# A change to a kernel

A Trainium2 kernel in raw Bass. Each change is traced through the code before it is run; then its result is given, and at the end why.

## The inputs

From the reference program:

~~~python
kernel_name = 'mk_seq_preln_d1_jaxref_r8_61decb'
_drawn_inputs = setup_inputs
def setup_inputs(seed: int=0):
    np.random.seed(seed)
    _w = jnp.asarray
    def _L0_attn_setup():
        import jax, jax.numpy as jnp
        import numpy as np
        import math
        NH, NKV, D = (32, 8, 128)
        def _alibi_slopes(n):
            cp2 = 2 ** math.floor(math.log2(n))
            base = 2.0 ** (-8.0 / cp2)
            slopes = base ** np.arange(1, cp2 + 1, dtype=np.float32)
            if cp2 != n:
                extra_base = 2.0 ** (-4.0 / cp2)
                extra = extra_base ** np.arange(1, 1 + 2 * (n - cp2), 2, dtype=np.float32)
                slopes = np.concatenate([slopes, extra])
            return slopes.astype(np.float32)
        key = jax.random.key(seed)
        k1, k2, k3 = jax.random.split(key, 3)
        B, S, H = (4, 128, 512)
        qkv_out = NH * D + 2 * NKV * D
        return {'hidden_states': jax.random.normal(k1, (B, S, H), jnp.float32) * 0.02, 'w_qkv': jax.random.normal(k2, (H, qkv_out), jnp.float32) * 0.02, 'w_o': jax.random.normal(k3, (NH * D, H), jnp.float32) * 0.02}
    _L0_attn_in = _L0_attn_setup()
    def _L0_ffn_setup():
        import jax, jax.numpy as jnp
        import numpy as np
        IN_F = 512
        OUT_F = 512
        N_CLUSTERS = 64
        THRESHOLD = 0.01
        TEMPERATURE = 0.1
        BATCH, SEQ = (4, 256)
        key = jax.random.key(seed)
        k1, k2, k3, k4, k5 = jax.random.split(key, 5)
        s = 1.0 / np.sqrt(IN_F)
        return {'input': jax.random.normal(k1, (BATCH, SEQ, IN_F), dtype=jnp.float32), 'weight': jax.random.normal(k2, (OUT_F, IN_F), dtype=jnp.float32) * s, 'bias': jax.random.uniform(k3, (OUT_F,), dtype=jnp.float32, minval=-s, maxval=s), 'centroids': jax.random.normal(k4, (N_CLUSTERS, IN_F), dtype=jnp.float32) * s, 'assignments': jax.random.randint(k5, (OUT_F,), 0, N_CLUSTERS, dtype=jnp.int32)}
    _L0_ffn_in = _L0_ffn_setup()
    _d = {'L0_attn_hidden_states': _L0_attn_in['hidden_states'], 'L0_attn_w_qkv': _L0_attn_in['w_qkv'], 'L0_attn_w_o': _L0_attn_in['w_o'], 'L0_ffn_weight': _L0_ffn_in['weight'], 'L0_ffn_bias': _L0_ffn_in['bias'], 'L0_ffn_centroids': _L0_ffn_in['centroids'], 'L0_ffn_assignments': _L0_ffn_in['assignments']}
    _x0 = _d['L0_attn_hidden_states']
    _d['L0_attn_hidden_states'] = jax.random.normal(jax.random.fold_in(jax.random.key(seed), 1), (8, 256, 512), dtype=_x0.dtype)
    del _x0
    return _d
def setup_inputs(seed=0):
    import zlib
    import numpy as np
    out = dict(_drawn_inputs(seed))
    spreads = {}
    factors = {'L0_ffn_bias': 3.354}
    for name, (base, spread) in spreads.items():
        noise = np.random.default_rng([zlib.crc32(name.encode()), seed]).standard_normal(out[name].shape)
        drawn = base * np.exp(spread * noise) if base else spread * noise
        out[name] = jnp.asarray(drawn.astype(out[name].dtype))
    for name, factor in factors.items():
        out[name] = (out[name] * factor).astype(out[name].dtype)
    return out
~~~

## The kernel

This version passes the check below. Parts that the changes do not touch are left out, as marked.

~~~python
from contextlib import ExitStack
import concourse.bass as bass
from concourse import mybir
ALU = mybir.AluOpType
ACT = mybir.ActivationFunctionType
F32 = mybir.dt.float32
F32R = mybir.dt.float32r
BF16 = mybir.dt.bfloat16
I32 = mybir.dt.int32
AX_X = mybir.AxisListType.X
P = 128
BATCH, SEQ, HID = 8, 256, 512
NH, NKV, D = 32, 8, 128
HPG = NH // NKV
TOK = BATCH * SEQ
# ... lines 16 to 18 left out
QUADS = TOK // UT
TPQ = UT // P
UNITS = NKV * QUADS
# ... lines 22 to 26 left out
CLUSTERS = 64
# ... lines 28 to 37 left out
STEPS = 7
# ... lines 39 to 44 left out
COMBINED = 14
# ... lines 46 to 48 left out
STEP_PARTS = 2 * STEPS
W_PARTS = 2 * STEPS
def build(nc, x_in, w_qkv, w_o, w_ffn, b_ffn, cents, assign, out):
    ctx = ExitStack()
    with ctx:
        def sem(name):
            return ctx.enter_context(nc.semaphore(name))
# ... lines 56 to 72 left out
        xr = sb("xr", [P, STEPS, 2, 2, SEQ], F32R, att)
# ... lines 74 to 77 left out
        wt = sb("wt", [P, 3, WPAIRS, SEQ], F32, att)
# ... lines 79 to 88 left out
        whole = ExitStack()
        ring_whole = sb("ring_whole", [P, RING, 512], F32, whole)
        whole.close()
        ring = sb("ring", [P, RING, 512], F32R, att)
# ... lines 93 to 97 left out
        bias = sb("bias", [P, HPG, SEQ], F32, att)
        dist = sb("dist", [P, SEQ], F32, att)
# ... lines 100 to 112 left out
        xb_hi = sb("xb_hi", [P, NC, UT], F32R, ffn)
        xb_lo = sb("xb_lo", [P, NC, UT], F32R, ffn)
        wT_hi = sb("wT_hi", [P, NC, HID], F32R, ffn)
        wT_lo = sb("wT_lo", [P, NC, HID], F32R, ffn)
        selected = sb("selected", [P, TILES * HID], F32, ffn)
        cT = sb("cT", [P, NC, 2, CLUSTERS], F32R, ffn)
        bias_bc = sb("bias_bc", [P, HID], F32, ffn)
        quad_hits = sb("quad_hits", [P, QUADS * CLUSTERS], BF16, ffn)
        any_hit = sb("any_hit", [P, CLUSTERS], BF16, ffn)
        cluster_sel = sb("cluster_sel", [CLUSTERS, P], BF16, ffn)
        ffn.close()
        turned = nc.dram_tensor("turned", [CHUNKS, P, 512], F32, kind="Internal").ap()
        turned_v = nc.dram_tensor("turned_v", [P, UT], F32, kind="Internal").ap()
        xs = nc.dram_tensor("xs", [QUADS, P, STEPS * 4 * SEQ], F32, kind="Internal").ap()
        ps = ctx.enter_context(nc.psum_tensor("ps", [P, 8, 512], F32))
        PJ = (0, 1)
        TR = (2, 3)
        PV = (4, 5)
        SC = (6, 7)
        tile_loaded = [sem(f"tile_loaded{t}") for t in range(TPQ)]
        x_loaded = [None] + [sem(f"x_loaded{q}") for q in range(1, QUADS)]
        first_loaded = [sem(f"first_loaded{c}") for c in range(NC)]
        first_o_loaded = sem("first_o_loaded")
        w_loaded = [sem(f"w_loaded{c}") for c in range(NC)]
        o_loaded = [sem(f"o_loaded{h}") for h in range(HPG)]
        assign_loaded = sem("assign_loaded")
        wc_loaded = sem("wc_loaded")
        bias_loaded = sem("bias_loaded")
        x0_saved = sem("x0_saved")
        x_saved = sem("x_saved")
        x_back = [sem(f"x_back{part}") for part in range(3)]
        stored = sem("stored")
        pool_step = sem("pool_step")
        pool_marks = sem("pool_marks")
        ident_ready = sem("ident_ready")
        dist_sq = sem("dist_sq")
        wo_split = sem("wo_split")
        wo_ready = sem("wo_ready")
        w_lo_done = sem("w_lo_done")
        t_lo_done = sem("t_lo_done")
        qk_lo_done = sem("qk_lo_done")
        bias_ready = sem("bias_ready")
        ffn_consts = sem("ffn_consts")
        bias_scaled = sem("bias_scaled")
        late_scaled = sem("late_scaled")
        bias_added = sem("bias_added")
        ln_mm = sem("ln_mm")
        step_mm = sem("step_mm")
        pv_mm = sem("pv_mm")
        wo_mm = sem("wo_mm")
        s_mm = sem("s_mm")
        wT_mm = sem("wT_mm")
        logitT_mm = sem("logitT_mm")
        logit_mm = sem("logit_mm")
        dense_mm = sem("dense_mm")
        sel_mm = sem("sel_mm")
        w_hi_done = sem("w_hi_done")
        dist_sqrt = sem("dist_sqrt")
        std_ready = sem("std_ready")
        x_hi_done = sem("x_hi_done")
        ln_hi_done = sem("ln_hi_done")
        copied = sem("copied")
        qk_hi_done = sem("qk_hi_done")
        pT_hi_done = sem("pT_hi_done")
        oT_hi_done = sem("oT_hi_done")
        exp_done = sem("exp_done")
        v_hi_done = sem("v_hi_done")
# ... lines 180 to 185 stand in the diff
        t_sum = sem("t_sum")
        x_lo_done = sem("x_lo_done")
        combined = sem("combined")
        dist_ready = sem("dist_ready")
        var_ready = sem("var_ready")
        ln_step = sem("ln_step")
        ln_ready = sem("ln_ready")
        ln_lo_done = sem("ln_lo_done")
        ffn_step = sem("ffn_step")
        onehot_ready = sem("onehot_ready")
        p_turned = sem("p_turned")
        p_out = [sem(f"p_out{c}") for c in range(CHUNKS)]
        p_in = [sem(f"p_in{c}") for c in range(CHUNKS)]
        pT_lo_done = sem("pT_lo_done")
        oT_lo_done = sem("oT_lo_done")
        scores_biased = sem("scores_biased")
        lo_biased = sem("lo_biased")
        dve_marks = sem("dve_marks")
        rinv_done = sem("rinv_done")
        v_turned = sem("v_turned")
        v_out = sem("v_out")
        v_in = sem("v_in")
        v_lo_done = sem("v_lo_done")
        added = sem("added")
        wT_lo_done = sem("wT_lo_done")
        cl_max_done = sem("cl_max_done")
        hits_done = sem("hits_done")
        dense_out = sem("dense_out")
        any_ready = sem("any_ready")
        csel_ready = sem("csel_ready")
        final = sem("final")
        block = ctx.enter_context(nc.Block())
        LN_STEPS = 6
        FFN_STEPS = 4
        LAST = UNITS - 1
        WT_BANKS = (PV[0], TR[0], PV[1], TR[1], PJ[1])
        LOGIT_BANK = TR[0]
        MASK_BANK = PJ[1]
        STORES = ((0, 4), (4, 4), (8, 4), (12, 2), (14, 1), (15, 1))
        def bank_a(kv):
            return ps[:, TR[1], 0:SEQ] if kv else ps[:, PJ[0]:PJ[1] + 1, 0:SEQ]
        def bank_c(kv):
            return ps[:, TR[0], 0:SEQ] if kv else ps[:, SC[0]:SC[1] + 1, 0:SEQ]
        def pair_bank(n, a):
            if n % 2 and n < 6:
                return (SC[0], SC[1], TR[0])[a]
            return (PJ[0], PJ[1], TR[1])[a]
        def kept(buffer, kv):
            return wt[:, buffer, KV, :] if kv else wt[:, buffer, 0:KV, :]
        def q_part(part, f, b):
            return part[:, f::2, b * SEQ:(b + 1) * SEQ]
        def k_part(part, b):
            return kT[:, 2 * b:2 * b + 2, part, :]
        def tokens(ap):
            return ap.rearrange("p (t k) -> p t k", t=2)
        def x_blocks(L, second):
            if second:
                return ps[:, PV[0]:PV[1] + 1, :]
            return ps[:, SC[0]:SC[1] + 1, :] if L == 0 else ps[:, TR[0]:TR[1] + 1, :]
        def halves(view, k):
            return view[:, :, k * 2 * P:(k + 1) * 2 * P].rearrange("p h (c t) -> p h c t", c=2)
        def by_half(ap):
            return ap.rearrange("p c (h t) -> p h c t", h=2)
        def x_sum(L, t):
            if L == 0:
                return ring_whole[:, t, :].rearrange("p (c t) -> p c t", c=2)
            slot = {T1: 1, T2: 2, T3: 0, T4: 1, B12: 0}[t]
# ... lines 253 to 271 left out
        def raw_chunk(g, c):
            if isinstance(g, int) and g == 0:
                at = (QUADS - 1) * TPQ * HID
                return acc[:, at:at + QKV_W] if c == NC - 1 else raw[:, (0, 2, 1)[c], :]
# ... lines 276 to 278 left out
        def w_partial(g, c, s):
            return (first_sums if isinstance(g, int) and g == 0 and c == 1 else w_sums)[:, s, :, :]
# ... lines 281 to 288 left out
        def w_count(g, c, n):
            if isinstance(g, int) and g == 0:
# ... lines 291 to 293 left out
        def w_lo_count(g, n):
            if isinstance(g, int) and g == 0:
# ... lines 296 to 301 left out
        def out_bank(u, k):
            return PJ[1] if isinstance(u, int) and u == UNITS else (TR[0], TR[1], PJ[1], PJ[0])[k]
        FIRST_SC = (SC[0], SC[1], PJ[1], PJ[0], PJ[1], PJ[0], SC[0], SC[1])
        def is_first(u):
            return isinstance(u, int) and u == 0
# ... lines 307 to 310 left out
        def score_slices(i):
            b, qt, pair = i // 4, i // 2 % 2, i % 2
            heads = (2 * pair, 2 * pair + 1)
            if qt == 0:
                return b, qt, [(h, (h % 2) * SEQ, 0, h * P, 8 * b + h) for h in heads]
            return b, qt, [(h, (h % 2) * SEQ, 1 + pair, (h % 2) * SEQ, 8 * b + HPG + h) for h in heads]
        def chunk_blocks(c):
            b, part = c // 3, c % 3
            if part == 0:
                return b, 0, 0, [(0, h * P) for h in range(HPG)]
            kt = part - 1
            return b, 1, kt, [(1 + h // 2, (h % 2) * SEQ + kt * P) for h in range(HPG)]
# ... lines 323 to 327 left out
        def oT_view(part, k):
            return part[:, k % 3, :].rearrange("p (h i c) -> p h i c", i=P // BLK, h=HPG)
# ... lines 330 to 332 left out
        def _(sp):
# ... lines 334 to 339 left out
            def load_x(q):
                sp.dma_start(acc[:, q * TPQ * HID:(q + 1) * TPQ * HID].rearrange("p (t d) -> p t d", t=TPQ),
                             x_in[q * UT:(q + 1) * UT, :].rearrange("(t p) d -> p t d", p=P)).then_inc(x_loaded[q], 16)
# ... lines 343 to 350 left out
            load_x(1)
            flat = xr[:].bitcast(F32).rearrange("p n s c t -> p (n s c t)")
            for slot, n, count in ((0, 2, 2), (5, 1, 3), (2, 1, 4), (3, 1, 5), (4, 1, 6), (6, 1, 7)):
                sp.wait_ge(x_lo_done, count)
                at = slice(slot * 4 * SEQ, (slot + n) * 4 * SEQ)
                sp.dma_start(xs[0, :, at], flat[:, at]).then_inc(x0_saved, 16)
# ... lines 357 to 378 left out
            load_x(2)
            sp.wait_ge(onehot_ready, 1)
            sp.wait_ge(w_lo_done, W_PARTS)
            load_x(3)
            turn_half(0, 0)
            turn_half(0, 1)
            with sp.Fori(1, LAST) as v:
                turn_v(v)
                turn_half(v, 0)
                turn_half(v, 1)
            sp.wait_ge(step_mm, STEP_PARTS * UNITS)
            sp.dma_start(w_raw[:], w_ffn.rearrange("(t p) d -> p t d", p=P)).then_inc(wc_loaded, 16)
            sp.dma_start(c_raw[:], cents).then_inc(wc_loaded, 16)
            sp.dma_start(bias_bc[:], b_ffn.rearrange("(a n) -> a n", a=1).broadcast_to([P, HID])).then_inc(bias_loaded, 16)
            turn_v(LAST)
            turn_half(LAST, 0)
            turn_half(LAST, 1)
            for t, n in STORES:
                sp.wait_ge(final, t + n)
                sp.dma_start(out[t * P:(t + n) * P, :].rearrange("(t p) d -> p t d", p=P),
                             acc[:, t * HID:(t + n) * HID].rearrange("p (t d) -> p t d", t=n)).then_inc(stored, 16)
            sp.wait_ge(stored, 16 * len(STORES))
        @block.gpsimd
        def _(pool):
            pool.sem_inc(pT_lo_done, CHUNKS)
            pool.memset(ident[:], 0.0).then_inc(pool_step, 1)
            pool.memset(ones[:], 1.0).then_inc(ffn_consts, 1)
            pool.iota(cluster_id[:], [[0, 1]], base=0, channel_multiplier=1,
                      allow_small_or_imprecise_dtypes=True).then_inc(ffn_consts, 1)
            pool.iota(dist[:], [[-1, SEQ]], base=P, channel_multiplier=1,
                      allow_small_or_imprecise_dtypes=True).then_inc(pool_step, 1)
            pool.wait_ge(pool_step, 2)
            pool.affine_select(out=ident[:], in_=ident[:], compare_op=ALU.not_equal, fill=1.0, base=0,
                               pattern=[[-1, P]], channel_multiplier=1).then_inc(ident_ready, 1)
            pool.tensor_scalar(dist[:], dist[:], 1.0, None, ALU.max).then_inc(dist_sq, 1)
            pool.wait_ge(ident_ready, 1)
            pool.tensor_tensor(fold[:], ident[:, 0:CLUSTERS], ident[:, CLUSTERS:P], ALU.add).then_inc(ffn_consts, 1)
            def load_w(g, c):
                rows = w_qkv[c * P:(c + 1) * P, :]
                kv = rows[:, NH * D:].rearrange("p (a n) -> p a n", a=2)[:, :, bass.ds(g * D, D)]
                slot = raw_chunk(1, c)
                pool.dma_start(slot[:, 0:HPG * D], rows[:, bass.ds(g * (HPG * D), HPG * D)]).then_inc(w_loaded[c], 16)
                pool.dma_start(slot[:, HPG * D:QKV_W].rearrange("p (a n) -> p a n", a=2), kv).then_inc(w_loaded[c], 16)
            O_SLOT = (1, 2, 0, 1)
            def load_o(g, h):
                pool.dma_start(raw[:, O_SLOT[h], 0:HID], w_o[bass.ds(g * (HPG * D) + h * D, D), :]).then_inc(o_loaded[h], 16)
            def split_o(g, h):
                if isinstance(g, int) and g == 0:
                    pool.wait_ge(first_o_loaded, 16)
                    source = acc[:, rows(2, h, 1)]
                else:
                    pool.wait_ge(o_loaded[h], g * 16)
                    source = raw[:, O_SLOT[h], 0:HID]
                pool.sem_inc(pool_marks, 1)
                pool.tensor_scalar(wo_hi[:, h, :], source, 1.0, 1.0, ALU.mult, ALU.mult).then_inc(pool_step, 1)
                pool.wait_ge(pool_step, g * HPG + 2 + h + 1)
                pool.tensor_tensor(wo_lo[:, h, :], source, wo_hi[:, h, :].bitcast(F32), ALU.subtract).then_inc(wo_split, 1)
            def wo_done(g):
                pool.wait_ge(wo_split, g * HPG + HPG)
                pool.sem_inc(wo_ready, 1)
            def w_lo_part(g, c, n):
                pool.wait_ge(w_hi_done, w_count(g, c, n))
                pool.tensor_tensor(w_lo[:, n, c, :, :], w_source(g, c, n), w_hi[:, n, c, :, :].bitcast(F32),
                                   ALU.subtract).then_inc(w_lo_done, 1)
            def t_lo_part(L, i):
                t = X_ORDER[i]
                pool.wait_ge(x_hi_done, X_HIS * L + 4 + i + 1)
                pool.tensor_tensor(xr[:, X_SLOT[t], 1, :, :], x_sum(L, t), xr[:, X_SLOT[t], 0, :, :].bitcast(F32),
                                   ALU.subtract).then_inc(t_lo_done, 1)
            def save_x(L):
                flat = xr[:].bitcast(F32).rearrange("p n s c t -> p (n s c t)")
# ... lines 450 to 463 stand in the diff
                                   ALU.subtract).then_inc(qk_lo_done, 1)
            def q_lo(u, order, buffer, f, b):
                pool.wait_ge(qk_hi_done, u * 6 + order + 1)
                pool.tensor_tensor(q_part(qT_lo, f, b), kept(buffer, False), q_part(qT_hi, f, b).bitcast(F32),
                                   ALU.subtract).then_inc(qk_lo_done, 1)
            def pT_lo_part(u, c):
                pool.wait_ge(pT_hi_done, u * CHUNKS + c + 1)
                pool.tensor_tensor(ring_slot(c), whole_slot(c), pT_hi[:, c % 2, :].bitcast(F32),
                                   ALU.subtract).then_inc(pT_lo_done, 1)
            def v_lo_part(u):
                pool.wait_ge(v_hi_done, u + 1)
                pool.tensor_tensor(v_lo[:].rearrange("p t (a e) -> p a t e", a=P // BLK),
                                   vT[:].rearrange("p (a t e) -> p a t e", a=P // BLK, t=TPQ),
                                   v_hi[:].rearrange("p t (a e) -> p a t e", a=P // BLK).bitcast(F32),
                                   ALU.subtract).then_inc(v_lo_done, 1)
            def scale_bias(g):
                pool.wait_ge(scores_biased, g * (SCORE_BANKS * QUADS))
                pool.sem_inc(pool_marks, 1)
                pool.tensor_scalar(bias[:], bias[:], ALIBI_BASE ** HPG, 1.0, ALU.mult, ALU.mult).then_inc(bias_ready, 1)
            def body(g, k, prepare=False):
# ... lines 484 to 501 stand in the diff
                    scale_bias(g)
                pT_lo_part(u, 2)
                pT_lo_part(u, 3)
                q_lo(u, 2, FIRST, 1, 0)
                k_lo(u, 3, SECOND, 0)
                q_lo(u, 4, SECOND, 0, 0)
                if split_new:
                    split_o(g, 3)
                    wo_done(g)
# ... lines 511 to 517 stand in the diff
                        if n == 0:
                            pool.wait_ge(w_lo_done, g * W_PARTS + W_PARTS + 1)
                            pool.wait_ge(w_sum, g * 8 + 8 + 4)
                            load_w(g + 1, 3)
                if isinstance(u, int) and u < QUADS - 1:
                    for i in range(4):
                        t_lo_part(u + 1, i)
                    save_x(u + 1)
                v_lo_part(u)
                if prepare:
                    for c, n in LO_ORDER[5:]:
                        w_lo_part(g + 1, c, n)
                    pool.wait_ge(w_lo_done, g * W_PARTS + 2 * W_PARTS)
                    pool.wait_ge(w_sum, g * 8 + 16)
                    for h in range(3):
                        load_o(g + 1, h)
                if new_group:
                    pool.wait_ge(wo_mm, u * QTILES + QTILES)
                    split_o(g, 0)
                    pool.wait_ge(wo_split, g * HPG + 1)
                    load_o(g, 3)
                    split_o(g, 1)
                if k == 2 and not (isinstance(g, int) and g == NKV - 1):
                    pool.wait_ge(ln_mm, TPQ * QUADS)
                    for c in range(3):
                        load_w(g + 1, c)
            for n in range(STEPS):
                for c in range(2):
                    w_lo_part(0, c, n)
            k_lo(0, 0, FIRST, 1)
            q_lo(0, 1, FIRST, 0, 1)
            pool.wait_ge(dist_ready, 1)
            pool.affine_select(out=dist[:], in_=dist[:], compare_op=ALU.not_equal, fill=0.0, base=P,
                               pattern=[[-1, SEQ]], channel_multiplier=1).then_inc(dist_sq, 1)
            pool.wait_ge(dist_sq, 2)
            pool.affine_select(out=dist[:], in_=dist[:], compare_op=ALU.is_ge, fill=MASKED, base=P,
                               pattern=[[-1, SEQ]], channel_multiplier=1).then_inc(dist_sq, 1)
            pool.wait_ge(dist_sq, 3)
            q_lo(0, 2, FIRST, 1, 0)
            for h in range(HPG):
                i = pool.tensor_scalar(bias[:, h, :], dist[:], ALIBI_BASE ** (h + 1), 1.0, ALU.mult, ALU.mult)
                i.then_inc(dist_sq, 1)
            pool.wait_ge(dist_sq, 3 + HPG)
            pool.sem_inc(bias_ready, 1)
            k_lo(0, 3, SECOND, 0)
            q_lo(0, 4, SECOND, 0, 0)
            q_lo(0, 5, KEPT, 1, 1)
            for h in range(HPG):
                split_o(0, h)
            wo_done(0)
            for i in range(4):
                t_lo_part(1, i)
            save_x(1)
            v_lo_part(0)
            for k in range(1, QUADS):
                body(0, k, k == QUADS - 1)
            with pool.Fori(1, NKV - 1) as g:
                for k in range(QUADS):
                    body(g, k, k == QUADS - 1)
            for k in range(QUADS):
                body(NKV - 1, k)
            def with_bias(p, j):
                at = rows(p, j, 1)
                if p < 2:
                    pool.wait_ge(hits_done, p + 1)
                    pool.tensor_scalar(selected[:, at], bias_bc[:], selects(p)[:, j:j + 1], 1.0, ALU.mult,
                                       ALU.mult).then_inc(bias_scaled, 1)
                    pool.wait_ge(bias_scaled, p * TPQ + j + 1)
                else:
                    pool.wait_ge(late_scaled, (p - 2) * TPQ + j + 1)
                pool.tensor_tensor(selected[:, at], selected[:, at], acc[:, at], ALU.add).then_inc(bias_added, 1)
            u = UNITS
            pool.wait_ge(bias_loaded, 16)
            pT_lo_part(u, 0)
            pT_lo_part(u, 1)
            with_bias(0, 0)
            with_bias(0, 1)
            pT_lo_part(u, 2)
            pT_lo_part(u, 3)
            with_bias(0, 2)
            with_bias(0, 3)
            pT_lo_part(u, 4)
            pT_lo_part(u, 5)
            for p in range(1, QUADS):
                for j in range(TPQ):
                    with_bias(p, j)
        @block.scalar
        def _(act):
            act.sem_inc(pT_hi_done, CHUNKS)
            act.sem_inc(oT_hi_done, QTILES)
            act.sem_inc(cl_exp_done, 1)
            def ln_root(L):
                act.wait_ge(var_ready, L + 1)
                act.activation(rs[:, 1, :], rs[:, 0, :], ACT.Sqrt).then_inc(std_ready, 1)
            def x_hi_parts(L):
                if L == 1:
                    act.wait_ge(x0_saved, 6 * 16)
                elif L > 1:
                    act.wait_ge(x_saved, (L - 1) * 16)
                for h in range(2):
                    act.wait_ge(ln_mm, L * TPQ + h + 1)
                    act.activation(xr[:, 0:2, 0, :, h * P:(h + 1) * P],
                                   ps[:, ln_bank(L, 2 + h), :].rearrange("p (s c t) -> p s c t", s=2, c=2),
                                   ACT.Copy).then_inc(x_hi_done, 1)
                act.wait_ge(ln_mm, L * TPQ + TPQ)
                if L == 1:
                    act.wait_ge(w_lo_done, W_PARTS)
                elif L > 1:
                    act.wait_ge(t_lo_done, 4 * L - 4)
                act.activation(by_half(x_sum(L, B12)), halves(x_blocks(L, False), 0), ACT.Copy).then_inc(x_hi_done, 1)
                act.activation(by_half(xr[:, 5, 0, :, :]), halves(x_blocks(L, False), 1), ACT.Copy).then_inc(x_hi_done, 1)
            def t_hi_parts(L, first=0, end=4):
                for i in range(first, end):
                    t = X_ORDER[i]
                    act.wait_ge(t_sum, 4 * L + max(t, T2 if t == T1 else t) + 1)
                    act.activation(xr[:, X_SLOT[t], 0, :, :], x_sum(L, t), ACT.Copy).then_inc(x_hi_done, 1)
            def w_hi_part(g, c, n):
                if isinstance(g, int) and g == 0:
                    act.wait_ge(first_loaded[c if n == 0 else c + 2], 32)
                    if n > 1 and n < STEPS - 1:
                        act.wait_ge(w_sum, 4 * c + {S2: 2, S1: 2, S3: 3, S4: 4}[(S2, S1, S3, S4)[n - 2]])
                else:
                    act.wait_ge(step_mm, g * (STEP_PARTS * QUADS) - STEP_PARTS + 2 * n + 2)
                    if n == 0:
                        act.wait_ge(w_loaded[c], g * 32)
                    elif n == 1 or n == STEPS - 1:
                        act.wait_ge(w_loaded[c + 2], g * 32)
                    else:
                        act.wait_ge(w_sum, g * 8 + 4 * c + {S2: 2, S1: 2, S3: 3, S4: 4}[(S2, S1, S3, S4)[n - 2]])
                act.activation(w_hi[:, n, c, :, :], w_source(g, c, n), ACT.Copy).then_inc(w_hi_done, 1)
            def keep(u, kv):
                act.wait_ge(step_mm, u * STEP_PARTS + (1 if kv else 2))
                if not is_first(u):
# ... lines 651 to 656 stand in the diff
            def q_hi(u, done, buffer, f, b):
                act.wait_ge(combined, u * COMBINED + done)
                act.activation(q_part(qT_hi, f, b), kept(buffer, False), ACT.Copy).then_inc(qk_hi_done, 1)
            def pT_hi_part(u, c):
                act.wait_ge(pv_mm, u * CHUNKS + c - 1)
                act.wait_ge(p_in[c], u * 16)
                act.activation(pT_hi[:, c % 2, :], whole_slot(c), ACT.Copy).then_inc(pT_hi_done, 1)
            def oT_hi_part(u, k):
                act.wait_ge(pv_mm, u * CHUNKS + LAST_CHUNK[k] + 1)
                act.activation(oT_view(oT_hi, k), pv_view(k), ACT.Copy).then_inc(oT_hi_done, 1)
            def exps(u, i):
                b, qt, heads = score_slices(i)
                act.wait_ge(scores_biased, u * SCORE_BANKS + i + 1)
                for h, _, tile, col, n in heads:
                    s = prob[:, tile, col:col + (qt + 1) * P]
                    ins = act.activation(s, s, ACT.Exp, bias=negmax[:, n:n + 1], scale=-1.0, accum_out=rowsum[:, n:n + 1])
                ins.then_inc(exp_done, 1)
            def normalise(u, pair):
                act.wait_ge(rinv_done, u * PAIRS + pair + 1)
                for i in (2 * pair, 2 * pair + 1):
                    b, qt, heads = score_slices(i)
                    for h, _, tile, col, n in heads:
                        s = prob[:, tile, col:col + (qt + 1) * P]
                        ins = act.activation(s, s, ACT.Copy, scale=rinv[:, n:n + 1])
                ins.then_inc(probs_ready, 1)
            def v_hi_part(u):
                act.wait_ge(v_in, u * 16 + 16)
                act.wait_ge(pv_mm, u * CHUNKS + CHUNKS)
                act.activation(v_hi[:].rearrange("p t (a e) -> p a t e", a=P // BLK),
                               vT[:].rearrange("p (a t e) -> p a t e", a=P // BLK, t=TPQ), ACT.Copy).then_inc(v_hi_done, 1)
            def ln_hi(L, j):
                act.wait_ge(ln_mm, L * TPQ + j + 1)
                act.activation(ffn_x(L - QUADS)[0][:, :, j * P:(j + 1) * P],
                               ps[:, ln_bank(L, j), :].rearrange("p (c t) -> p c t", c=NC), ACT.Copy).then_inc(ln_hi_done, 1)
            def w_ffn_hi(t):
                act.wait_ge(wT_mm, t + 1)
                if t < NC:
                    act.activation(wT_hi[:, :, t * P:(t + 1) * P], ps[:, WT_BANKS[t], :].rearrange("p (c t) -> p c t", c=NC),
                                   ACT.Copy).then_inc(wT_hi_done, 1)
                else:
                    act.activation(cT[:, :, 0, :], ps[:, WT_BANKS[NC], 0:NC * CLUSTERS].rearrange("p (c n) -> p c n", c=NC),
                                   ACT.Copy).then_inc(wT_hi_done, 1)
            def copy_logits(p):
                act.wait_ge(v_lo_done, UNITS)
                act.wait_ge(logitT_mm, p + 1)
                act.activation(logitT[:], ps[:, LOGIT_BANK, :], ACT.Copy).then_inc(logitT_copied, 1)
            def cluster_exps(p):
                act.wait_ge(cl_max_done, p + 1)
                for j in range(TPQ):
                    at = slice(j * CLUSTERS, (j + 1) * CLUSTERS)
                    ins = act.activation(cl_exp[:, at], ps[:, LOGIT_BANK, at], ACT.Exp,
                                         bias=cl_bias[:, j:j + 1], scale=INV_TEMP, accum_out=cl_sum[:, j:j + 1])
                ins.then_inc(cl_exp_done, 1)
            def scaled_bias(p):
                act.wait_ge(hits_done, p + 1)
                for j in range(TPQ):
                    act.activation(selected[:, rows(p, j, 1)], bias_bc[:], ACT.Copy,
                                   scale=selects(p)[:, j:j + 1]).then_inc(late_scaled, 1)
            def body(g, k, prepare=False):
                u = g * QUADS + k
# ... lines 717 to 722 stand in the diff
                keep(u, True)
                if attn:
                    pT_hi_part(u, 0)
                    exps(u - 1, SCORE_BANKS - 2)
                keep(u, False)
                if attn:
# ... lines 729 to 740 stand in the diff
                if attn:
                    pT_hi_part(u, 3)
                q_hi(u, 9, FIRST, 1, 0)
                if last:
                    ln_root(4)
                k_hi(u, 11, SECOND, 0)
                q_hi(u, 12, SECOND, 0, 0)
                if attn:
# ... lines 749 to 754 stand in the diff
                    pT_hi_part(u, 5)
                exps(u, 0)
                if attn:
                    oT_hi_part(u, 3)
                if front:
                    x_hi_parts(u + 1)
                exps(u, 1)
                if front:
                    t_hi_parts(u + 1)
                v_hi_part(u)
                exps(u, 2)
                normalise(u, 0)
                if last:
                    for t in range(NC):
                        w_ffn_hi(t)
                exps(u, 3)
                normalise(u, 1)
                if prepare:
                    w_hi_part(g + 1, 1, 0)
                    w_hi_part(g + 1, 1, 1)
                exps(u, 4)
                exps(u, 5)
                normalise(u, 2)
                if prepare:
                    for n in range(2, STEPS):
                        w_hi_part(g + 1, 1, n)
                if last:
                    for j in range(TPQ):
                        ln_hi(4, j)
                    w_ffn_hi(NC)
            act.wait_ge(dist_sq, 1)
            act.activation(bias[:, 0, :], dist[:], ACT.Sqrt).then_inc(dist_sqrt, 1)
            ln_root(0)
            w_hi_part(0, 0, 0)
            w_hi_part(0, 1, 0)
            w_hi_part(0, 0, 1)
            w_hi_part(0, 1, 1)
            x_hi_parts(0)
            for n in (2, 3):
                for c in range(2):
                    w_hi_part(0, c, n)
            t_hi_parts(0, 0, 2)
            for n in (4, 5, 6):
                for c in range(2):
                    w_hi_part(0, c, n)
            t_hi_parts(0, 2, 4)
            for k in range(QUADS):
                body(0, k, k == QUADS - 1)
            with act.Fori(1, NKV - 1) as g:
                for k in range(QUADS):
                    body(g, k, k == QUADS - 1)
            for k in range(QUADS):
                body(NKV - 1, k)
            u = UNITS
            pT_hi_part(u, 0)
            exps(u - 1, 6)
            exps(u - 1, 7)
            normalise(u - 1, 3)
            pT_hi_part(u, 1)
            copy_logits(0)
            ln_root(5)
            cluster_exps(0)
            for j in range(TPQ):
                ln_hi(5, j)
            oT_hi_part(u, 0)
            pT_hi_part(u, 2)
            pT_hi_part(u, 3)
# ... lines 822 to 841 left out
        def _(dve):
# ... lines 843 to 847 left out
            dve.sem_inc(oT_lo_done, QTILES)
            dve.sem_inc(added, QTILES)
            def ln_stats_of(L, quad, j):
                ins = dve.bn_stats(stats[:, j, :], acc[:, rows(quad, j, 1)])
                if j == ln_order(L)[-1]:
                    ins.then_inc(ln_step, 1)
            def ln_var(L):
                dve.wait_ge(ln_step, L * LN_STEPS + 1)
                dve.sem_inc(dve_marks, 1)
# ... lines 857 to 873 left out
            def ln_apply(L, j, quad):
# ... lines 875 to 878 left out
                elif L >= QUADS:
                    dve.wait_ge(step_mm, STEP_PARTS * UNITS)
                dve.tensor_scalar(ln_tile(L, j), acc[:, rows(quad, j, 1)], meanvar[:, j, 0:1], rs[:, 5, j:j + 1],
                                  ALU.subtract, ALU.mult).then_inc(ln_ready, 1)
            def ln_lo(L, j):
                hi, lo = ffn_x(L - QUADS)
                at = slice(j * P, (j + 1) * P)
                dve.wait_ge(ln_hi_done, (L - QUADS) * TPQ + j + 1)
                dve.tensor_tensor(lo[:, :, at], ps[:, ln_bank(L, j), :].rearrange("p (c t) -> p c t", c=NC),
                                  hi[:, :, at].bitcast(F32), ALU.subtract).then_inc(ln_lo_done, 1)
            def x_lo_b1(L, h):
                dve.wait_ge(x_hi_done, X_HIS * L + h + 1)
                part = xr[:, 0:2, :, :, h * P:(h + 1) * P]
                dve.tensor_tensor(part[:, :, 1, :, :], ps[:, ln_bank(L, 2 + h), :].rearrange("p (s c t) -> p s c t", s=2, c=2),
                                  part[:, :, 0, :, :].bitcast(F32), ALU.subtract).then_inc(x_lo_done, 1)
            def x_lo_b2(L):
                dve.wait_ge(x_hi_done, X_HIS * L + 4)
                dve.tensor_tensor(by_half(xr[:, 5, 1, :, :]), halves(x_blocks(L, False), 1),
                                  by_half(xr[:, 5, 0, :, :]).bitcast(F32), ALU.subtract).then_inc(x_lo_done, 1)
            def x_sums(L, t):
                first, second = x_blocks(L, False), x_blocks(L, True)
# ... lines 900 to 907 left out
                in0, in1 = {T1: (by_half(x_sum(L, B12)), halves(second, 0)),
                            T2: (halves(first, 1), by_half(x_sum(L, T1))),
                            T3: (halves(first, 1), by_half(x_sum(L, B12))),
                            T4: (halves(second, 1), by_half(x_sum(L, T2)))}[t]
                dve.tensor_tensor(by_half(x_sum(L, t)), in0, in1, ALU.subtract).then_inc(t_sum, 1)
            def t_lo(i):
                t = X_ORDER[i]
                dve.wait_ge(x_hi_done, 4 + i + 1)
                dve.tensor_tensor(xr[:, X_SLOT[t], 1, :, :], x_sum(0, t), xr[:, X_SLOT[t], 0, :, :].bitcast(F32),
                                  ALU.subtract).then_inc(x_lo_done, 1)
            def w_partials(g, c):
                first = isinstance(g, int) and g == 0
                if first:
# ... lines 921 to 937 left out
            def combine(u, n, kv):
                part = 1 if kv else 2
                at = u * COMBINED
                dve.wait_ge(step_mm, u * STEP_PARTS + 2 * n + part)
                def add(into, other, banks):
                    dve.tensor_tensor(kept(into, kv), banks(kv), kept(other, kv), ALU.add).then_inc(combined, 1)
                if n == 1:
                    dve.wait_ge(copied, u * 2 + part)
# ... lines 946 to 950 left out
                elif n == 3:
                    dve.wait_ge(combined, at + 2 + part)
# ... lines 953 to 955 left out
                elif n == 4:
                    dve.wait_ge(combined, at + 4 + part)
                    dve.wait_ge(qk_lo_done, u * QK_LOS + part)
# ... lines 959 to 962 left out
                else:
                    dve.wait_ge(combined, at + (8 if kv else 10))
# ... lines 965 to 993 left out
            def add_out(u, quad, k):
                dve.wait_ge(wo_mm, u * QTILES + k + 1)
                at = rows(quad, k, 1)
                dve.tensor_tensor(acc[:, at], ps[:, out_bank(u, k), :], acc[:, at], ALU.add).then_inc(added, 1)
            def add_bias(u, group, i):
# ... lines 999 to 1004 left out
                if qt == 0:
                    h0, _, tile, col, _ = heads[0]
                    dve.tensor_tensor(prob[:, tile, col:col + 2 * P].rearrange("p (h k) -> p h k", h=2),
                                      ps[:, score_bank(u, i), :].rearrange("p (h s k) -> p h s k", h=2, s=2)[:, :, 1, :],
                                      bias[:, h0:h0 + 2, P:SEQ], ALU.add).then_inc(lo_biased, 1)
                    dve.wait_ge(lo_biased, u * 4 + 2 * b + i % 2 + 1)
                dve.sem_inc(dve_marks, 1)
# ... lines 1012 to 1017 left out
            def invert_sums(u, pair):
                dve.wait_ge(exp_done, u * SCORE_BANKS + 2 * pair + 2)
                at = slice(pair * HPG, (pair + 1) * HPG)
                dve.reciprocal(rinv[:, at], rowsum[:, at]).then_inc(rinv_done, 1)
# ... lines 1022 to 1037 left out
            def cluster_hits(p):
# ... lines 1039 to 1050 left out
                dve.sem_inc(hits_done, 1)
            def dense_part(p, j):
                n = p * TPQ + j
                at = rows(p, j, 1)
                dve.wait_ge(dense_mm, n + 1)
                dve.wait_ge(bias_added, n + 1)
                dve.scalar_tensor_tensor(selected[:, at], ps[:, dense_bank(n), :], selects(p)[:, j:j + 1], selected[:, at],
                                         ALU.mult, ALU.add).then_inc(dense_out, 1)
            def body(g, k, prepare=False):
                u = g * QUADS + k
                quad = (k + QUADS - 1) % QUADS
                attn = not is_first(u)
                front = isinstance(u, int) and u < QUADS - 1
                last = isinstance(u, int) and u == LAST
# ... lines 1065 to 1088 left out
                if last:
# ... lines 1090 to 1097 left out
                if last:
# ... lines 1099 to 1109 left out
                if attn:
                    oT_lo_part(u, 2)
                    add_out(u, quad, 0)
                add_bias(u, g, 0)
                add_bias(u, g, 1)
                if attn:
                    oT_lo_part(u, 3)
                    add_out(u, quad, 1)
# ... lines 1118 to 1124 left out
                if last:
# ... lines 1126 to 1132 left out
                if last:
                    for t in range(NC):
                        w_ffn_lo(t)
                if attn:
                    add_out(u, quad, 2)
# ... lines 1138 to 1141 left out
                if attn:
                    add_out(u, quad, 3)
                turn(u, 1)
                turn(u, 2)
                if last:
# ... lines 1147 to 1150 left out
                if not last:
# ... lines 1152 to 1193 left out
            def finish(t, n):
                at = slice(t * HID, (t + n) * HID)
                mask = ps[:, MASK_BANK, :].bitcast(I32).rearrange("p (a n) -> p a n", a=1).broadcast_to([P, n, HID])
                dve.wait_ge(dense_out, t + n)
                dve.copy_predicated(acc[:, at].rearrange("p (t n) -> p t n", t=n), mask,
                                    selected[:, at].rearrange("p (t n) -> p t n", t=n)).then_inc(final, n)
            def ln_begin(L, quad):
                for j in range(TPQ):
                    ln_stats_of(L, quad, j)
                ln_var(L)
            def ln_rest(L, quad):
                ln_scale(L)
                for j in range(TPQ):
                    ln_apply(L, j, quad)
# ... lines 1208 to 1267 left out
        def _(pe):
# ... lines 1269 to 1276 left out
            pe.sem_inc(pv_mm, CHUNKS)
            pe.sem_inc(wo_mm, QTILES)
# ... lines 1279 to 1289 left out
            def wait_operands(g, u, n):
# ... lines 1291 to 1293 left out
                elif isinstance(u, int) and u < QUADS:
# ... lines 1295 to 1299 left out
                elif n in (0, 2, 4):
                    pe.wait_ge(x_back[n // 2], u * 16 - 16 * (QUADS - 1))
            def wait_bank(u, n, a):
                kv = a == KV
                if n == 0:
                    if not is_first(u):
                        if u is not None and isinstance(u, int) and u == 1 and not kv:
# ... lines 1307 to 1319 left out
            def project_step(g, u, n):
                wait_operands(g, u, n)
                for m, a in enumerate((KV, 1, 0) if n == 0 else (KV, 0, 1)):
                    wait_bank(u, n, a)
                    terms = [((w_hi[:, n, c, a, :], w_lo[:, n, c, a, :]), (xr[:, n, 0, c, :], xr[:, n, 1, c, :]))
                             for c in range(2)]
                    ins = three_pass(ps[:, pair_bank(n, a), 0:SEQ], terms, True, True)
                    if m != 1:
                        ins.then_inc(step_mm, 1)
# ... lines 1329 to 1342 left out
            def scores(u, i):
# ... lines 1344 to 1349 left out
                for h, col, _, _, _ in heads:
                    q0 = b * SEQ + qt * P
                    q_hi, q_lo = qT_hi[:, h, q0:q0 + P], qT_lo[:, h, q0:q0 + P]
                    dst = ps[:, score_bank(u, i), col:col + SEQ]
# ... lines 1354 to 1382 left out
            def dense(p, j):
                at = slice(j * P, (j + 1) * P)
# ... lines 1385 to 1388 left out
                terms = [((x_hi[:, c, at], x_lo[:, c, at]), (wT_hi[:, c, :], wT_lo[:, c, :])) for c in range(NC)]
                three_pass(ps[:, dense_bank(n), :], terms, True, True).then_inc(dense_mm, 1)
            def body(g, k):
                u = g * QUADS + k
                attn = not is_first(u)
                front = isinstance(u, int) and u < QUADS - 1
                last = isinstance(u, int) and u == LAST
                for n in range(STEPS):
                    project_step(g, u, n)
                    if attn and n >= 3:
                        if n == 3:
                            pe.wait_ge(v_lo_done, u)
                            if isinstance(u, int) and u < QUADS:
# ... lines 1402 to 1428 left out
                if last:
# ... lines 1430 to 1439 left out
                if last:
# ... lines 1441 to 1520 left out
def kernel(**inputs):
# ... lines 1522 to 1535 left out
    return r.results[0]["out"].reshape(BATCH, SEQ, HID)
~~~

## The check

Each version is built for the chip and then run in the instruction-level simulator with its race detector on. The run must end, and the outputs must be finite and agree with the reference within bounds. A version can fail by a data race, a semaphore race, a deadlock, NaN or inf, wrong values, a read of memory that it has not written, or a refusal by the build. The simulator fills memory that was never written with NaN and refuses most reads of bytes that still belong to an earlier tile. The race detector takes semaphore waits and drains, with what follows from them, as order. Queue order serves between TensorE's matmuls and transposes, except in the row-tile case below; on another engine it does not order a compute instruction's write after an earlier compute instruction's read, whatever the distance. It also counts as data races, when nothing orders them, two engines on one PSUM bank and 32-partition quadrant, reads included; two matmuls from different row tiles of one tiling mode into one bank and quadrant; and two Pool instructions in which different Q7 cores both read or both write the same 16 partitions, the cores being counted from each operand's start partition. A wait on an engine's compute instruction covers its earlier compute instructions. Most reads of SBUF or PSUM bytes last written under another tensor's name are refused, padding included.

## Change 1, to the kernel above

~~~diff
--- before.py
+++ after.py
@@ -180,6 +180,7 @@
         wT_hi_done = sem("wT_hi_done")
         logitT_copied = sem("logitT_copied")
         cl_exp_done = sem("cl_exp_done")
+        act_marks = sem("act_marks")
         probs_ready = sem("probs_ready")
         dve_step = sem("dve_step")
         w_sum = sem("w_sum")
@@ -450,14 +451,6 @@
                 pool.wait_ge(x_lo_done, 7 + 3 * L)
                 pool.wait_ge(t_lo_done, 4 * L)
                 pool.dma_start(xs[L], flat).then_inc(x_saved, 16)
-            X_PARTS = ((0, 2), (2, 4), (4, 7))
-            def load_x(u, quad, part):
-                first, end = X_PARTS[part]
-                pool.wait_ge(step_mm, u * STEP_PARTS + 2 * end)
-                pool.sem_inc(pool_marks, 1)
-                at = slice(first * 4 * SEQ, end * 4 * SEQ)
-                flat = xr[:].bitcast(F32).rearrange("p n s c t -> p (n s c t)")
-                pool.dma_start(flat[:, at], xs[quad, :, at]).then_inc(x_back[part], 16)
             def k_lo(u, order, buffer, b):
                 pool.wait_ge(qk_hi_done, u * 6 + order + 1)
                 pool.tensor_tensor(k_part(1, b), tokens(kept(buffer, True)), k_part(0, b).bitcast(F32),
@@ -484,18 +477,11 @@
                 u = g * QUADS + k
                 new_group = k == 0
                 new_out = k == 1
-                last = isinstance(u, int) and u == LAST
-                late = not isinstance(u, int) or u >= QUADS - 1
-                def back(part):
-                    if late and not last:
-                        load_x(u, (k + 1) % QUADS, part)
                 split_new = new_out and not (isinstance(g, int) and g == 0)
                 pT_lo_part(u, 0)
-                back(0)
                 if split_new:
                     split_o(g, 2)
                 pT_lo_part(u, 1)
-                back(1)
                 k_lo(u, 0, FIRST, 1)
                 q_lo(u, 1, FIRST, 0, 1)
                 if new_group:
@@ -511,7 +497,6 @@
                 pT_lo_part(u, 4)
                 pT_lo_part(u, 5)
                 q_lo(u, 5, KEPT, 1, 1)
-                back(2)
                 if prepare:
                     for c, n in LO_ORDER[:5]:
                         w_lo_part(g + 1, c, n)
@@ -651,6 +636,16 @@
                     act.wait_ge(qk_lo_done, u * QK_LOS)
                     act.wait_ge(v_turned, u)
                 act.activation(kept(KEPT, kv), bank_a(kv), ACT.Copy).then_inc(copied, 1)
+            X_PARTS = ((0, 2), (2, 4), (4, 7))
+            def load_x(u, quad, part):
+                first, end = X_PARTS[part]
+                if isinstance(u, int) and u == QUADS - 1:
+                    act.wait_ge(x_saved, 16 * (QUADS - 1))
+                act.wait_ge(step_mm, u * STEP_PARTS + 2 * end)
+                act.sem_inc(act_marks, 1)
+                at = slice(first * 4 * SEQ, end * 4 * SEQ)
+                flat = xr[:].bitcast(F32).rearrange("p n s c t -> p (n s c t)")
+                act.dma_start(flat[:, at], xs[quad, :, at]).then_inc(x_back[part], 16)
             def k_hi(u, done, buffer, b):
                 act.wait_ge(combined, u * COMBINED + done)
                 act.activation(k_part(0, b), tokens(kept(buffer, True)), ACT.Copy).then_inc(qk_hi_done, 1)
@@ -717,6 +712,10 @@
                 attn = not is_first(u)
                 front = isinstance(u, int) and u < QUADS - 1
                 last = isinstance(u, int) and u == LAST
+                late = not isinstance(u, int) or u >= QUADS - 1
+                def back(part):
+                    if late and not last:
+                        load_x(u, (k + 1) % QUADS, part)
                 def prep(*steps):
                     for n in steps if prepare else ():
                         w_hi_part(g + 1, 0, n)
@@ -729,12 +728,14 @@
                     exps(u - 1, SCORE_BANKS - 1)
                     pT_hi_part(u, 1)
                     normalise(u - 1, 3)
+                back(0)
                 k_hi(u, 1, FIRST, 1)
                 q_hi(u, 2, FIRST, 0, 1)
                 prep(0, 1)
                 if attn:
                     oT_hi_part(u, 0)
                     pT_hi_part(u, 2)
+                back(1)
                 if front:
                     ln_root(u + 1)
                 prep(2, 3)
@@ -749,6 +750,7 @@
                     oT_hi_part(u, 1)
                     pT_hi_part(u, 4)
                 q_hi(u, 14, KEPT, 1, 1)
+                back(2)
                 prep(4, 5, 6)
                 if attn:
                     oT_hi_part(u, 2)
~~~

### Trace

1. Hunks in order.
   - New semaphore `act_marks`.
   - Pool loses `X_PARTS` and `load_x`: the waits on `step_mm`, the `pool_marks` increments, and the DMAs `xs[quad]` to `xr` that raise `x_back[part]`.
   - Pool `body` loses `last`, `late`, `back` and the calls `back(0)`, `back(1)`, `back(2)`.
   - Scalar gains `load_x`, with an added wait `x_saved >= 48` at u == 3.
   - Scalar `body` gains `late`, `back`, and three calls: before `k_hi(u, 1...)`, after `pT_hi_part(u, 2)`, and after `q_hi(u, 14...)`.

2. Names and legality. The removed Pool locals `last` and `late` have no remaining use in the printed Pool body. `act_marks` is only incremented, so no wait can be confused by it. The DMA runs F32 to F32 through `bitcast(F32)`, so there is no cast; the Trainium skill's DMA page allows plain copies from the ACT queue as HWDGE. Part 2 is 3*4*256 floats, 12 KiB contiguous per partition over 128 partitions, far below 65,535 descriptors per engine. `quad` is a Python integer, and the register form of u already appears in Scalar waits.

3. Counts. Loads run for u = 3..30, one per part. PE waits `u * 16 - 48`: u=4 needs 16 (from u=3), u=17 needs 224 (14 loads, 3..16), u=31 needs 448 (28 loads). The load in u needs `step_mm >= u*14 + 4`, +8 or +14, which follows PE's own wait on the preceding load at n = 0, 2, 4. Only one load per semaphore is therefore in flight, and increments cannot mix.

4. Does u=3 overwrite `xr` while a save still reads it, or read `xs` too early? Pool's `save_x(3)` raises `x_saved` to 48 and is issued from another queue now. The line `act.wait_ge(x_saved, 16 * (QUADS - 1))` precedes the first load. Each save is serialised: `x_hi_parts(L)` waits for `(L - 1) * 16`, so 48 means all three have landed. That covers xs[1..3] for quads loaded in u=4, 5, 6 as well. For xs[0], sp stores six pieces, slots 0-1, 5, 2, 3, 4, 6, and Scalar already waited `x0_saved >= 96` in `x_hi_parts(1)`. Both the DRAM reads and the overwrites of `xr` are ordered on this engine.

5. Other accesses to `xr`. DVE and Pool low-part writes for L=3 precede the save through its waits on `x_lo_done` and `t_lo_done`; hence `x_saved` covers them. Scalar's high parts precede those low parts by `x_hi_done`. PE reads of slots 0-1, 2-3, 4-6 end at step_mm +4, +8, +14. A wait on the last matmul covers the earlier ones, the uncounted m=1 group included.

6. Can Scalar block at `back(0)`? It needs both halves of step 1. PE performs attention work inside steps only for `n >= 3`, so step 1 needs banks SC0, SC1, TR0, weights and x. `exps(u-1, 6)`, `exps(u-1, 7)`, `normalise(u-1, 3)` and both `keep` calls already stand before it. Weights for a new group come from the previous body's `w_hi_part` calls and Pool's tail, none behind this wait. `wait_bank` for n=1 is left out in part; nothing printed ties it to `k_hi(u, 1)`.

7. Can it block at `back(1)`? `pT_hi_part(u, 2)` waits `pv_mm >= u*6 + 1`. With six initial increments, this is chunk 0 of the body, which PE issues only after `project_step` 3. Thus +8 is already met there, and no new dependency arises.

8. `back(2)` now precedes `pT_hi_part(u, 5)`'s surroundings, whereas Pool had it after `pT_lo_part(u, 5)`. Could step 6 depend on chunk 5? `q_hi(u, 14...)` before it waits for the fourteenth and last combine increment. DVE issues in order, and step 6's product must be in one of those fourteen; so +14 is implied by an existing wait.

9. What did Pool's removed waits protect? `w_lo_part` overwrites `w_lo` after `w_hi_done`, behind Scalar's wait `g*56 - 14 + 2n + 2` on `step_mm`. `k_lo` and `q_lo` follow `qk_hi_done`, reached from `combined` and this unit's `step_mm`, behind the previous unit's scores on PE. `split_o(g, 2)` follows the `wo_mm` wait in the k=0 body. `scale_bias` has `scores_biased`. `load_w` at k == 2 follows Pool's waited `wo_split` and `ln_mm`. None leaned on the lost waits; Pool merely runs earlier.

10. Loop edges: body(0, 3) is static with u=3 and gets the extra wait; g = 1..6 has non-integer u, so `late` holds and `last` is false; in group 7 loads run for k = 0..2 and stop at u=31. PE at u=31 uses the u=30 load of quad 3, `(2+1) % 4`. That matches.

11. Weighing: the riskiest new access is the u=3 load into `xr` from the Scalar queue against Pool's save DMA, closed by the wait `x_saved >= 48`. The main residual is the unseen part of `wait_bank` for a cycle at `back(0)`. The forecast is a pass.

Verdict before the run: it passes the check (chance of passing: 90 in 100).

### Result

The version passed the check.

## Why change 1 passed

A near version failed with a data race:

~~~text
RaceCondition: Single-core race (core 0)
WRITE(xr) without proper synchronization with prior op READ(xr) that updates x_saved to 48, but this WRITE only waited on x_saved >= 32. Both are SDMA packets (numbered per (queue, engine) ring, over the whole run, in the order their producers registered them): prior is packets on SWDGE queue 0 (qPoolDynamic) engines 0,1,2,3,4,5,6,7,8,9,10,11,12,13,14,15 (#2 on engine 0); current is packets on HWDGE queue of Activation (qActDynamicHW) engines 0,1,2,3,4,5,6,7,8,9,10,11,12,13,14,15 (#0 on engine 0): different DMA queues, and nothing but a waited semaphore orders packets across queues. Remedy: wa [cut]
[cut]
~~~

From that version to this one:

~~~diff
--- before.py
+++ after.py
@@ -640,4 +640,6 @@
             def load_x(u, quad, part):
                 first, end = X_PARTS[part]
+                if isinstance(u, int) and u == QUADS - 1:
+                    act.wait_ge(x_saved, 16 * (QUADS - 1))
                 act.wait_ge(step_mm, u * STEP_PARTS + 2 * end)
                 act.sem_inc(act_marks, 1)
~~~

The weak place is the first load, at u = 3. `save_x(3)` on Pool sends `pool.dma_start(xs[L], flat)`, which reads all of `xr`. The load that overwrites `xr` now comes from Scalar's queue. Its wait `step_mm >= u * STEP_PARTS + 2 * end` covers TensorE's reads, but not the save's. Scalar's own last wait on the saves, in `x_hi_parts(3)`, is `x_saved >= 32`.

The near version lacks `act.wait_ge(x_saved, 16 * (QUADS - 1))`. Its message gives these numbers: the read raises `x_saved` to 48, the write waited only on 32, one packet on `qPoolDynamic`, the other on `qActDynamicHW`. The added wait for 48 orders all of save 3 before the load. Saves 1 and 2 landed before it, through the waits for 16 and 32.

The deciding rule is the message's: only a waited semaphore orders packets across queues. The Trainium skill's DMA page agrees, in that a DMA's data has landed only at its full count. Before the change, save and load shared Pool's queue; there that page has an earlier descriptor's read finished when a later one completes, which likely protected this pair.

The same wait covers the later reads of `xs[1]`, `xs[2]` and `xs[3]`. `xs[0]` is covered by `x0_saved >= 96`.

On a chip. No chip run of this version is shown, and a pass in the simulator leaves that open.

The trace in hindsight. The forecast was right. Step 4 decided it: it asked about save 3 against the load from another queue and closed it with the wait for 48. The recounts hold: `x_back` needs 16, 224 and 448 at u = 4, 17 and 31; `pv_mm >= u*6 + 1` is chunk 0 of the body. Step 6 left part of `wait_bank` open; the completed run settles that no cycle arises at `back(0)`. Step 8 leaned on the unprinted branch for step 6, though the wait at the top of `combine` supports it. Step 9's "behind the previous unit's scores on PE" rests on left-out PE lines; the pass settles in the simulator that Pool needed none of the removed waits.

To carry over. When a DMA moves to another engine's queue, list the earlier DMAs on the old queue that touch the same buffer, and check that the new issuer is ordered after the full semaphore count of each of them.
